# A change to a kernel

A Trainium2 kernel in Tile. Each change is traced through the code before it is run; then its result is given, and at the end why.

## The inputs

From the reference program:

~~~python
kernel_name = 'mk_macaron_d2_jaxref_r8_c251b0'
~~~

The reference program's inputs, by name, type and shape:

~~~text
L0_attn_hidden_states: float32 [4, 512, 128]
L0_attn_wq: float32 [128, 1024]
L0_attn_wk: float32 [128, 1024]
L0_attn_wv: float32 [128, 1024]
L0_attn_wo: float32 [1024, 128]
L0_attn_rel_emb: float32 [32, 16]
L0_ffn_W_r: float32 [128, 128]
L0_ffn_W_k: float32 [128, 128]
L0_ffn_W_v: float32 [128, 128]
L0_ffn_mu_r: float32 [128]
L0_ffn_mu_k: float32 [128]
L1_attn_Wz: float32 [128, 128]
L1_attn_bz: float32 [128]
L1_attn_Wh: float32 [128, 128]
L1_attn_bh: float32 [128]
L1_attn_gamma: float32 [128]
L1_attn_beta: float32 [128]
L1_ffn_wqkv: float32 [2, 128, 1536]
L1_ffn_q_scale: float32 [2, 64]
L1_ffn_k_scale: float32 [2, 64]
L1_ffn_wo: float32 [2, 512, 128]
L1_ffn_ln_g: float32 [2, 128]
L1_ffn_ln_b: float32 [2, 128]
L1_ffn_w1: float32 [2, 128, 682]
L1_ffn_b1: float32 [2, 682]
L1_ffn_w2: float32 [2, 341, 128]
L1_ffn_b2: float32 [2, 128]
~~~

## The kernel

This version passes the check below. Lines that stand in the diff are not repeated here, as marked.

~~~python
from contextlib import ExitStack
import concourse.bass as bass
import concourse.tile as tile
from concourse import mybir
from concourse._compat import with_exitstack
FP = mybir.dt.float32
AF = mybir.ActivationFunctionType
ALU = mybir.AluOpType
AX = mybir.AxisListType
PSUM = bass.MemoryType.PSUM
DRAM = bass.MemoryType.DRAM
P = 128
B, T, D = 4, 512, 128
NT = T // P
EPS = 1e-5
H0, DK = 16, 64
NB, MAXD = 32, 128
NPAIR0 = H0 // 2
NREL = 2 * T - 1
WW = 2 * T - P
DEPTH, H1, DH, WIN = 2, 8, 64, 64
INNER = H1 * DH
HID = 341
NHC = 3
KEYS = 2 * WIN
DX = DH + 1
QK_SCALE = 8.0
NEG = -1.0e30
BIG = 3.0e38
V_MUR, V_MUK, V_BZ, V_BH = 0, 1, 2, 3
V_LNG, V_LNB, V_B1A, V_B1G = 4, 6, 8, 14
V_B2, V_GAMMA, V_BETA = 20, 22, 23
NVEC = 24
R_QK = 0
NROW = R_QK + DEPTH * 2 * 2 * DH
@with_exitstack
def tile_macaron(ctx: ExitStack, tc: tile.TileContext, i: dict, out: bass.AP):
    nc = tc.nc
    const = ctx.enter_context(tc.tile_pool(name="const", bufs=1))
    psA = ctx.enter_context(tc.tile_pool(name="psA", bufs=2, space=PSUM))
    psS = ctx.enter_context(tc.tile_pool(name="psS", bufs=4, space=PSUM))
    small = ctx.enter_context(tc.tile_pool(name="small", bufs=4))
    dram = ctx.enter_context(tc.tile_pool(name="dram", bufs=1, space=DRAM))
    def cload(name, shape, src, eng=None):
# ... lines 45 to 53 stand in the diff
    w_k = cload("w_k", [D, D], i["L0_ffn_W_k"], nc.scalar)
# ... lines 55 to 202 stand in the diff
        return h, ((slice(0, 64), slice(0, T)), (slice(64, 128), slice(1, T + 1)))
    def local_layer(pool, lane, l, box):
        wqkv, wo, w1, w2 = wqkv_sb[l], wo1_sb[l], w1_sb[l], w2_sb[l]
        cs, sn = cos_sb[l], sin_sb[l]
        h = box[0]
        kT, va, vo = lane
        half = DH // 2
        qT = pool.tile([P, H1 // 2, T], FP, tag="qT", name="qT")
        oT = qT
        us, es = {}, {}
        def rotate(t):
            pq = psA.tile([P, 2, INNER], FP, tag="A", name="pq")
            for g in range(2):
                nc.tensor.matmul(
                    pq[:, g, :], lhsT=h[:, t * P : (t + 1) * P],
                    rhs=wqkv[:, g * INNER : (g + 1) * INNER], start=True, stop=True,
                )
            p4 = pq.rearrange("p g (h d) -> p g h d", d=DH)
            sq = pool.tile([P, 2 * INNER], FP, tag="w", name="sq", bufs=3)
            nc.scalar.activation(sq, pq.rearrange("p g c -> p (g c)"), AF.Square)
            u = pool.tile([P, 2 * INNER], FP, tag="u", name="u", bufs=3)
            w = pool.tile([P, 2 * INNER], FP, tag="w", name="w", bufs=3)
            u4 = u.rearrange("p (g h d) -> p g h d", g=2, d=DH)
            w4 = w.rearrange("p (g h d) -> p g h d", g=2, d=DH)
            ct = cs[:, t].unsqueeze(2).to_broadcast([P, 2, H1, DH])
            st = sn[:, t].unsqueeze(2).to_broadcast([P, 2, H1, DH])
            nc.vector.tensor_tensor(u4, p4, ct, ALU.mult)
            nc.vector.tensor_tensor(w4[..., :half], p4[..., half:], st[..., :half], ALU.mult)
# ... lines 231 to 239 stand in the diff
                u3, u3, rn.unsqueeze(2).to_broadcast([P, 2 * H1, DH]), ALU.mult
            )
            us[t] = u
        def values(t):
            pv = psS.tile([P, H1, DH], FP, tag="S", name="pv")
            nc.tensor.matmul(
                pv, lhsT=h[:, t * P : (t + 1) * P], rhs=wqkv[:, 2 * INNER :], start=True, stop=True
            )
            nc.scalar.copy(va[:, t, :, :DH], pv)
        def turn(t):
            u = us.pop(t)
            for g in range(2):
                ptp = psS.tile([P, H1 // 2, P], FP, tag="S", name="ptp")
                for pr in range(H1 // 2):
                    c = g * INNER + pr * P
                    nc.tensor.transpose(ptp[:, pr, :], u[:, c : c + P], ident)
                if g == 0:
                    nc.scalar.copy(qT[:, :, t * P : (t + 1) * P], ptp)
                else:
                    nc.scalar.copy(kT[:, :, WIN + t * P : WIN + (t + 1) * P], ptp)
        def soften(t):
            sc = psA.tile([P, 2, H1 // 2, KEYS], FP, tag="A", name="sc")
            for pr in range(H1 // 2):
                for blk in range(2):
                    q0 = t * P + blk * WIN
                    for j in range(2):
                        hp = slice(j * DH, (j + 1) * DH)
                        nc.tensor.matmul(
                            sc[blk * WIN : (blk + 1) * WIN, j, pr, :], lhsT=qT[hp, pr, q0 : q0 + WIN],
                            rhs=kT[hp, pr, q0 : q0 + KEYS], start=True, stop=True,
                        )
            e = pool.tile([P, H1, KEYS], FP, tag="e", name="e", bufs=3)
            mask = mask_sb[:, 0 if t == 0 else 1, :].unsqueeze(1).to_broadcast([P, H1, KEYS])
            nc.vector.tensor_tensor(e, sc.rearrange("p j r k -> p (j r) k"), mask, ALU.add)
            mx = small.tile([P, H1], FP, tag="mx", name="mx")
            nc.vector.tensor_reduce(mx, e, AX.X, ALU.max)
# ... lines 276 to 282 stand in the diff
            pT = pool.tile([P, H1, P], FP, tag="pT", name="pT")
            for j in range(2):
                ptp = psS.tile([P, H1 // 2, P], FP, tag="S", name="ptp")
                for pr in range(H1 // 2):
                    nc.tensor.transpose(ptp[:, pr, :], e[:, j * (H1 // 2) + pr, :], ident)
                nc.scalar.copy(pT[:, j * (H1 // 2) : (j + 1) * (H1 // 2), :], ptp)
            o = pool.tile([P, H1, DH], FP, tag="o", name="o")
            for r in range(2):
                po = psS.tile([P, H1 // 2, DX], FP, tag="S", name="po")
                for hh in range(H1 // 2):
                    hd = r * (H1 // 2) + hh
                    for blk in range(2):
                        nc.tensor.matmul(
                            po[blk * WIN : (blk + 1) * WIN, hh, :],
                            lhsT=pT[:, (hd % 2) * (H1 // 2) + hd // 2, blk * WIN : (blk + 1) * WIN],
                            rhs=(va if blk else vo)[:, t, hd, :], start=True, stop=True,
                        )
                rc = small.tile([P, H1 // 2, 1], FP, tag="rc", name="rc")
                nc.vector.reciprocal(rc, po[:, :, DH:])
                nc.vector.tensor_tensor(
                    o[:, r * (H1 // 2) : (r + 1) * (H1 // 2), :], po[:, :, :DH],
                    rc.to_broadcast([P, H1 // 2, DH]), ALU.mult,
                )
            of = o.rearrange("p h d -> p (h d)")
            ptp = psS.tile([P, H1 // 2, P], FP, tag="S", name="pto")
            for pr in range(H1 // 2):
                nc.tensor.transpose(ptp[:, pr, :], of[:, pr * P : (pr + 1) * P], ident)
            nc.scalar.copy(oT[:, :, t * P : (t + 1) * P], ptp)
        for t in range(NT):
            values(t)
            rotate(t)
            if t == NT - 1:
                nc.sync.dma_start(out=vo[64:128], in_=va[0:64])
                nc.sync.dma_start(out=vo[0:64, 1:], in_=va[64:128, : NT - 1])
            if t > 0:
                turn(t - 1)
                soften(t - 1)
            yield
        turn(NT - 1)
        soften(NT - 1)
        yield
        for t in range(NT):
            weigh(t)
            yield
        pj = psS.tile([P, T], FP, tag="S", name="pj")
        for pr in range(H1 // 2):
            nc.tensor.matmul(
                pj, lhsT=wo[:, pr, :], rhs=oT[:, pr, :], start=(pr == 0), stop=(pr == H1 // 2 - 1)
            )
        h2, parts = shifted(pool, "h2")
        for rows_, cols in parts:
            nc.vector.tensor_tensor(h2[rows_, cols], pj[rows_, :], h[rows_, cols], ALU.add)
        yield
        xc, rs = centred(pool, h2[:, :T])
        hn = pool.tile([P, T], FP, tag="hn", name="hn")
        nc.gpsimd.tensor_tensor(hn, xc, rs, ALU.mult)
        yield
        hid = pool.tile([P, NHC, T], FP, tag="hid", name="hid", bufs=1)
        for c in range(NHC):
            n = min(P, HID - c * P)
            pag = psA.tile([P, 2, T], FP, tag="A", name="pag")
            for g in range(2):
# ... lines 345 to 351 stand in the diff
        yield
        pf = psS.tile([P, T], FP, tag="S", name="pf")
        for c in range(NHC):
            n = min(P, HID - c * P)
            nc.tensor.matmul(
                pf, lhsT=w2[:n, c, :], rhs=hid[:n, c, :], start=(c == 0), stop=(c == NHC - 1)
            )
        h3, parts = shifted(pool, "h")
        for rows_, cols in parts:
            nc.vector.scalar_tensor_tensor(
                h3[rows_, cols], pf[rows_, :], vecs[rows_, V_B2 + l : V_B2 + l + 1], h2[rows_, cols],
                ALU.add, ALU.add,
            )
        box[0] = h3
        yield
    def local_stage(pool, lane, b):
        xT = xTs[b]
        xc, rs = centred(pool, xT)
        h, parts = shifted(pool, "h")
        for rows_, cols in parts:
            nc.gpsimd.tensor_tensor(h[rows_, cols], xc[rows_, :], rs[rows_, :], ALU.mult)
        yield
        box = [h]
        for l in range(DEPTH):
            yield from local_layer(pool, lane, l, box)
        for rows_, cols in parts:
            nc.vector.scalar_tensor_tensor(
                xT[rows_, :], box[0][rows_, cols], 0.5, xT[rows_, :], ALU.mult, ALU.add
            )
        yield
    def recurrence(pool, b):
        xT = xTs[b]
        xc, rs = centred(pool, xT)
        y = pool.tile([P, T], FP, tag="hn", name="y")
        nc.gpsimd.tensor_tensor(y, xc, rs, ALU.mult)
        pzh = psA.tile([P, 2, T], FP, tag="A", name="pzh")
# ... lines 388 to 398 stand in the diff
        nc.gpsimd.tensor_tensor(z, z, ra, ALU.mult)
        yield
        hT = pool.tile([P, T], FP, tag="ge", name="hT")
        nc.vector.tensor_tensor_scan(hT, co, z, 0.0, ALU.mult, ALU.add)
        nc.vector.scalar_tensor_tensor(xT, y, vec(V_BETA), xT, ALU.add, ALU.add)
        yield
        xc, rs = centred(pool, hT)
# ... lines 406 to 435 stand in the diff
            nc.scalar.dma_start(out=rel, in_=i["L0_attn_rel_emb"])
            onehot = rpool.tile([NB, NREL], FP, tag="onehot", name="onehot")
            nc.scalar.dma_start(out=onehot, in_=i["onehot"])
            trow = rpool.tile([H0, NREL], FP, tag="trow", name="trow")
            prel = psA.tile([P, 2, T], FP, tag="A", name="prel")
            nc.tensor.matmul(prel[:H0, 0, :], lhsT=rel, rhs=onehot[:, :T], start=True, stop=True)
            nc.tensor.matmul(prel[:H0, 1, : T - 1], lhsT=rel, rhs=onehot[:, T:], start=True, stop=True)
            nc.scalar.copy(trow[:, :T], prel[:H0, 0, :])
            nc.scalar.copy(trow[:, T:], prel[:H0, 1, : T - 1])
            nc.sync.dma_start(out=tdram, in_=trow)
        rows = l0w.tile([P, NROW], FP, tag="rows", name="rows")
        nc.scalar.dma_start(out=rows, in_=i["rows"].partition_broadcast(P))
        wqkv_sb, wo1_sb, w1_sb, w2_sb, cos_sb, sin_sb = [], [], [], [], [], []
        for l in range(DEPTH):
            wqkv_sb.append(cload(f"wqkv{l}", [D, 3 * INNER], i["L1_ffn_wqkv"][l]))
            wo1_sb.append(
                cload(f"wo{l}", [P, H1 // 2, D], i["L1_ffn_wo"][l].rearrange("(c p) d -> p c d", p=P))
            )
            w1_sb.append(cload(f"w1{l}", [D, 2 * HID], i["L1_ffn_w1"][l]))
            t = const.tile([P, NHC, D], FP, tag=f"w2{l}", name=f"w2{l}")
            nf = HID // P
            nc.sync.dma_start(
                out=t[:, :nf, :], in_=i["L1_ffn_w2"][l, : nf * P].rearrange("(c p) d -> p c d", p=P)
            )
            nc.sync.dma_start(out=t[: HID - nf * P, nf, :], in_=i["L1_ffn_w2"][l, nf * P :])
# ... lines 461 to 474 stand in the diff
            for tab, which in ((cos_sb[l], 0), (sin_sb[l], 1)):
                c0 = R_QK + (2 * l + which) * 2 * DH
                sc = rows[:, c0 : c0 + 2 * DH].unsqueeze(1).to_broadcast([P, NT, 2 * DH])
                tf = tab.rearrange("p n g d -> p n (g d)")
                nc.gpsimd.tensor_tensor(tf, tf, sc, ALU.mult)
        b1_sb = const.tile([P, DEPTH, 2, NHC], FP, tag="b1", name="b1")
        for l in range(DEPTH):
            pb = psS.tile([P, 2, NHC], FP, tag="S", name="pb")
            for g in range(2):
                for c in range(NHC):
                    n = min(P, HID - c * P)
                    c0 = g * HID + c * P
                    nc.tensor.matmul(
                        pb[:n, g, c : c + 1], lhsT=w1_sb[l][:, c0 : c0 + n], rhs=vec(V_LNB + l),
                        start=True, stop=True,
                    )
                    v0 = (V_B1G if g else V_B1A) + l * NHC + c
                    nc.vector.tensor_tensor(
# ... lines 493 to 525 stand in the diff
            nc.gpsimd.memset(kT[:, :, 0:WIN], 0.0)
            va = pool.tile([P, NT, H1, DX], FP, tag=f"va{n}", name="va", bufs=1)
            nc.gpsimd.memset(va[:, :, :, DH:], 1.0)
            vo = pool.tile([P, NT, H1, DX], FP, tag=f"vo{n}", name="vo", bufs=1)
            nc.gpsimd.memset(vo[0:64, 0], 0.0)
# ... lines 531 to 543 stand in the diff
    ident = np.eye(P, dtype=f4)
    flip = np.ascontiguousarray(ident[::-1])
    rel = np.arange(-(T - 1), T)
    far = np.abs(rel)
    start = np.array([8, 12, 16, 23, 32, 46, 64, 91])
    bucket = np.where(far < 8, far, 7 + (far[:, None] >= start).sum(1)) + np.where(rel > 0, NB // 2, 0)
    onehot = (np.arange(NB)[:, None] == bucket).astype(f4)
    p, c = np.arange(P)[:, None] % WIN, np.arange(KEYS)[None, :]
    seen = (c >= p) & (c <= p + WIN)
    first = seen & ((c >= WIN) | (np.arange(P)[:, None] >= WIN))
    mask = np.stack([first, seen], axis=1)
    mask = np.where(mask, f4(0.0), f4(NEG)).astype(f4)
    half = np.arange(0, DH, 2, dtype=f4)
    inv = (f4(1.0) / f4(10000.0) ** (half / f4(DH))).astype(f4)
    t = np.arange(T, dtype=f4)
    freqs = (t[:, None] * inv[None, :]).astype(f4).astype(np.float64)
    base = ((half + f4(0.4 * DH)) / f4(1.4 * DH)).astype(np.float64)
    scale = base[None, :] ** (((t - T // 2) / f4(WIN // 2)).astype(np.float64)[:, None])
    def table(a, signed):
        q, k = QK_SCALE * a * scale, a / scale
        both = np.stack([np.concatenate([-v if signed else v, v], axis=1) for v in (q, k)], axis=1)
        return np.ascontiguousarray(both.reshape(NT, P, 2, DH).transpose(1, 0, 2, 3).astype(f4))
    return {
        "ident": ident, "flip": flip, "onehot": onehot, "mask": mask,
        "cos": table(np.cos(freqs), False), "sin": table(np.sin(freqs), True),
    }
_WEIGHTS = [
    "L0_attn_wq", "L0_attn_wk", "L0_attn_wv", "L0_attn_wo", "L0_attn_rel_emb",
    "L1_attn_Wz", "L1_attn_Wh", "L1_ffn_wqkv", "L1_ffn_wo", "L1_ffn_w1", "L1_ffn_w2",
]
def _packed(inputs):
    import numpy as np
    vecs = np.zeros((P, NVEC), np.float32)
    vecs[:, V_MUR], vecs[:, V_MUK] = inputs["L0_ffn_mu_r"], inputs["L0_ffn_mu_k"]
    vecs[:, V_BZ], vecs[:, V_BH] = inputs["L1_attn_bz"], inputs["L1_attn_bh"]
    for l in range(DEPTH):
        vecs[:, V_B2 + l] = inputs["L1_ffn_b2"][l]
        vecs[:, V_LNG + l], vecs[:, V_LNB + l] = inputs["L1_ffn_ln_g"][l], inputs["L1_ffn_ln_b"][l]
        for c in range(NHC):
            n = min(P, HID - c * P)
            b1 = inputs["L1_ffn_b1"][l]
            vecs[:n, V_B1A + l * NHC + c] = b1[c * P : c * P + n]
            vecs[:n, V_B1G + l * NHC + c] = b1[HID + c * P : HID + c * P + n]
    vecs[:, V_GAMMA], vecs[:, V_BETA] = inputs["L1_attn_gamma"], inputs["L1_attn_beta"]
    parts = []
    for l in range(DEPTH):
        q, k = inputs["L1_ffn_q_scale"][l], inputs["L1_ffn_k_scale"][l]
        half = DH // 2
        parts += [q, k, q[half:], q[:half], k[half:], k[:half]]
    return {"vecs": vecs, "rows": np.concatenate(parts).astype(np.float32)}
def kernel(**inputs):
    import numpy as _np
    import concourse.bacc as _bacc
    import concourse.tile as _tile
    from concourse import mybir as _mybir
    from concourse.bass_utils import run_bass_kernel_spmd as _run
    inputs = {k: _np.asarray(v) for k, v in inputs.items()}
    sent = {"x": inputs["L0_attn_hidden_states"]}
    sent |= {k: inputs[k] for k in _WEIGHTS} | _packed(inputs) | _constants()
    sent |= {k: inputs[k].T for k in ("L0_ffn_W_r", "L0_ffn_W_k", "L0_ffn_W_v")}
    nc = _bacc.Bacc("TRN2", target_bir_lowering=False, num_devices=1)
    arrays, args = {}, {}
    for name, a in sent.items():
        a = _np.ascontiguousarray(a)
        arrays[f"in_{name}_dram"] = a
        args[name] = nc.dram_tensor(
            f"in_{name}_dram", a.shape, _mybir.dt.from_np(a.dtype), kind="ExternalInput"
        ).ap()
    out = nc.dram_tensor("out_0_dram", (B, T, D), FP, kind="ExternalOutput").ap()
    with _tile.TileContext(nc) as tc:
        tile_macaron(tc, args, out)
    r = _run(nc, [arrays], core_ids=[0])
    return r.results[0]["out_0_dram"]
~~~

## The check

Each version is built for the chip and then run in the instruction-level simulator with its race detector on. The run must end, and the outputs must be finite and agree with the reference within bounds. A version can fail by a data race, a semaphore race, a deadlock, NaN or inf, wrong values, a read of memory that it has not written, or a refusal by the build. The simulator fills memory that was never written with NaN and refuses most reads of bytes that still belong to an earlier tile. Tile gives a tile its slot at its first write; tiles of one tag take their slots in the order in which the code first writes them, while other ready work may be reordered; a deadlock over slots is found when the kernel is built.

## Change 1, to the kernel above

~~~diff
--- before.py
+++ after.py
@@ -45,9 +45,7 @@
         t = const.tile(shape, FP, tag=name, name=name)
         (eng or nc.sync).dma_start(out=t, in_=src)
         return t
-    x = const.tile([P, B, NT, D], FP, tag="x", name="x")
-    for b in range(B):
-        nc.sync.dma_start(out=x[:, b], in_=i["x"][b].rearrange("(n p) d -> p n d", p=P))
+    xTs = [const.tile([P, T], FP, tag=f"xT{b}", name="xT") for b in range(B)]
     ident = cload("ident", [P, P], i["ident"], nc.scalar)
     vecs = cload("vecs", [P, NVEC], i["vecs"], nc.scalar)
     w_r = cload("w_r", [D, D], i["L0_ffn_W_r"], nc.scalar)
@@ -55,148 +53,241 @@
     w_v = cload("w_v", [D, D], i["L0_ffn_W_v"], nc.scalar)
     eps = const.tile([P, 1], FP, tag="eps", name="eps")
     nc.gpsimd.memset(eps, EPS)
+    tiny = const.tile([P, 2], FP, tag="tiny", name="tiny")
+    nc.gpsimd.memset(tiny[:, 0:1], -1e-24)
+    nc.gpsimd.memset(tiny[:, 1:2], 1e-24)
+    ones_sb = const.tile([P, P], FP, tag="ones", name="ones")
+    nc.gpsimd.memset(ones_sb, 1.0 / D)
     def vec(col, n=P):
         return vecs[:n, col : col + 1]
-    def layernorm(src, dst):
-        st = small.tile([P, NT, nc.vector.BN_STATS_DIM], FP, tag="st", name="st")
-        mv = small.tile([P, NT, nc.vector.BN_AGGR_DIM], FP, tag="mv", name="mv")
-        for t in range(NT):
-            nc.vector.bn_stats(st[:, t, :], src[:, t, :])
-            nc.vector.bn_aggr(mv[:, t, :], st[:, t, :])
-        rstd = small.tile([P, NT], FP, tag="rstd", name="rstd")
-        nc.scalar.activation(rstd, mv[:, :, 1], AF.Sqrt, bias=eps)
-        nc.vector.reciprocal(rstd, rstd)
-        for t in range(NT):
-            nc.vector.tensor_scalar(
-                dst[:, t, :], src[:, t, :], mv[:, t, 0:1], rstd[:, t : t + 1], ALU.subtract, ALU.mult
-            )
-    def transposed(src):
-        pt = psS.tile([P, T], FP, tag="S", name="pt")
-        for t in range(NT):
-            nc.tensor.transpose(pt[:, t * P : (t + 1) * P], src[:, t, :], ident)
-        return pt
+    class Tables:
+        EXP_LN, GELU, SIGMOID = 6, 10, 2
+        def __init__(self):
+            self.set, self.load, self.users = None, None, []
+        @staticmethod
+        def after(ins, earlier):
+            tc.add_manual_dep(
+                ins, earlier.name,
+                mybir.DependencyInfo(mybir.DependencyClass.NoSync, mybir.DependencyReason.DATA),
+                reason="table",
+            )
+        def activation(self, which, *args, **kw):
+            if which != self.set:
+                load = nc.scalar.add_instruction(
+                    mybir.InstLoadActFuncSet(
+                        name=nc.get_next_instruction_name(), engine=mybir.EngineType.Activation,
+                        act_func_set_id=which,
+                    )
+                ).ins
+                for u in self.users:
+                    self.after(load, u)
+                self.set, self.load, self.users = which, load, []
+            ins = nc.scalar.activation(*args, **kw).ins
+            self.after(ins, self.load)
+            self.users.append(ins)
+    tables = Tables()
+    def act(*args, **kw):
+        func = args[2]
+        which = {AF.Gelu: Tables.GELU, AF.Sigmoid: Tables.SIGMOID}.get(func, Tables.EXP_LN)
+        tables.activation(which, *args, **kw)
+    def centred(pool, src, bufs=2):
+        pm = psS.tile([P, T], FP, tag="S", name="pm")
+        nc.tensor.matmul(pm, lhsT=ones_sb, rhs=src, start=True, stop=True)
+        xc = pool.tile([P, T], FP, tag="xc", name="xc", bufs=bufs)
+        nc.vector.scalar_tensor_tensor(xc, pm, -1.0, src, ALU.mult, ALU.add)
+        sq = pool.tile([P, T], FP, tag="hn", name="sqc", bufs=bufs)
+        nc.scalar.activation(sq, xc, AF.Square)
+        pv = psS.tile([P, T], FP, tag="S", name="pvar")
+        nc.tensor.matmul(pv, lhsT=ones_sb, rhs=sq, start=True, stop=True)
+        rs = pool.tile([P, T], FP, tag="rs", name="rs", bufs=bufs)
+        act(rs, pv, AF.Ln, bias=eps)
+        act(rs, rs, AF.Exp, scale=-0.5)
+        return xc, rs
     def rwkv(pool, b):
-        xb = x[:, b]
-        y = pool.tile([P, NT, D], FP, tag="y", name="y")
-        layernorm(xb, y)
-        pt = transposed(y)
+        xT = xTs[b]
+        xc, rs = centred(pool, xT)
         yT = pool.tile([P, T + 1], FP, tag="yT", name="yT")
         nc.gpsimd.memset(yT[:, 0:1], 0.0)
-        nc.scalar.copy(yT[:, 1:], pt)
+        nc.gpsimd.tensor_tensor(yT[:, 1:], xc, rs, ALU.mult)
+        yield
         diff = pool.tile([P, T], FP, tag="diff", name="diff")
         nc.gpsimd.tensor_tensor(diff, yT[:, 1:], yT[:, :T], ALU.subtract)
+        xk = pool.tile([P, T], FP, tag="xk", name="xk")
+        nc.vector.scalar_tensor_tensor(xk, diff, vec(V_MUK), yT[:, :T], ALU.mult, ALU.add)
         xr = pool.tile([P, T], FP, tag="xr", name="xr")
         nc.vector.scalar_tensor_tensor(xr, diff, vec(V_MUR), yT[:, :T], ALU.mult, ALU.add)
-        xk = pool.tile([P, T], FP, tag="xk", name="xk")
-        nc.vector.scalar_tensor_tensor(xk, diff, vec(V_MUK), yT[:, :T], ALU.mult, ALU.add)
         pk = psS.tile([P, T], FP, tag="S", name="pk")
         nc.tensor.matmul(pk, lhsT=w_k, rhs=xk, start=True, stop=True)
         kr = pool.tile([P, T], FP, tag="kr", name="kr")
         nc.scalar.activation(kr, pk, AF.Relu)
-        ka = pool.tile([P, T], FP, tag="ka", name="ka")
-        nc.gpsimd.tensor_tensor(ka, kr, kr, ALU.mult)
-        pr = psA.tile([P, 2, T], FP, tag="A", name="pr")
-        for t in range(NT):
-            s = slice(t * P, (t + 1) * P)
-            nc.tensor.matmul(pr[:, 0, s], lhsT=xr[:, s], rhs=w_r, start=True, stop=True)
-        for t in range(NT):
-            s = slice(t * P, (t + 1) * P)
-            nc.tensor.matmul(pr[:, 1, s], lhsT=ka[:, s], rhs=w_v, start=True, stop=True)
+        nc.gpsimd.tensor_tensor(kr, kr, kr, ALU.mult)
+        pr = psS.tile([P, T], FP, tag="S", name="pr")
+        nc.tensor.matmul(pr, lhsT=w_r, rhs=xr, start=True, stop=True)
         r = pool.tile([P, T], FP, tag="r", name="r")
-        nc.scalar.activation(r, pr[:, 0, :], AF.Sigmoid)
-        m = pool.tile([P, T], FP, tag="m", name="m")
-        nc.vector.tensor_tensor(m, pr[:, 1, :], r, ALU.mult)
-        xf = xb.rearrange("p n d -> p (n d)")
-        nc.vector.scalar_tensor_tensor(xf, m, 0.5, xf, ALU.mult, ALU.add)
-    def attention(pool, w, b, bias):
-        wq, wk, wv, wo = w
-        xb = x[:, b]
-        y = pool.tile([P, NT, D], FP, tag="y", name="y", bufs=1)
-        layernorm(xb, y)
-        pt = transposed(y)
-        yT = pool.tile([P, T], FP, tag="yT", name="yT")
-        nc.scalar.copy(yT, pt)
-        v = pool.tile([P, NT, H0 * DK], FP, tag="v", name="v", bufs=1)
-        for t in range(NT):
-            pv = psA.tile([P, 2, T], FP, tag="A", name="pv")
+        act(r, pr, AF.Sigmoid)
+        yield
+        pv = psS.tile([P, T], FP, tag="S", name="pv")
+        nc.tensor.matmul(pv, lhsT=w_v, rhs=kr, start=True, stop=True)
+        nc.vector.tensor_tensor(r, pv, r, ALU.mult)
+        nc.vector.scalar_tensor_tensor(xT, r, 0.5, xT, ALU.mult, ALU.add)
+        yield
+    def together(runs):
+        turn, runs = 0, list(runs)
+        while runs:
+            for r in list(runs):
+                if turn >= r[1] and next(r[0], "end") == "end":
+                    runs.remove(r)
+            turn += 1
+    def pe(ins):
+        return tc.keep_in_program_order(ins)
+    def attention(pool, wo, tdram):
+        AHEAD = 3
+        units = [(pr, b) for pr in range(NPAIR0) for b in range(B)]
+        yTs, oTs, ws, biases, qkTs, vs, es, pTs = {}, {}, {}, {}, {}, {}, {}, {}
+        flip = pool.tile([P, P], FP, tag="flip", name="flip", bufs=1)
+        nc.scalar.dma_start(out=flip, in_=i["flip"])
+        def prepare(b):
+            xc, rs = centred(pool, xTs[b], 1)
+            yTs[b] = pool.tile([P, T], FP, tag=f"yT{b}", name="yT", bufs=1)
+            nc.gpsimd.tensor_tensor(yTs[b], xc, rs, ALU.mult)
+            oTs[b] = pool.tile([P, NPAIR0, T], FP, tag=f"oT{b}", name="oT", bufs=1)
+        def shear_load(pr):
+            c = slice(pr * P, (pr + 1) * P)
+            ws[pr] = pool.tile([P, 3, P], FP, tag="w", name="w")
+            for g, name in enumerate(("wq", "wk", "wv")):
+                nc.sync.dma_start(out=ws[pr][:, g, :], in_=i["L0_attn_" + name][:, c])
+            us = []
+            for j in range(2):
+                u = pool.tile([P, WW], FP, tag="u", name="u", bufs=3)
+                nc.sync.dma_start(
+                    out=u,
+                    in_=bass.AP(tdram.tensor, tdram.offset + (2 * pr + j) * NREL, [[1, P], [1, WW]]),
+                )
+                us.append(u)
+            return us
+        def shear(pr, j, u):
+            if j == 0:
+                biases[pr] = pool.tile([P, 2, WW], FP, tag="bias", name="bias")
+            pu = psA.tile([P, 2, T], FP, tag="A", name="pu")
             for g in range(2):
-                nc.tensor.matmul(
-                    pv[:, g, :], lhsT=yT[:, t * P : (t + 1) * P], rhs=wv[:, g * T : (g + 1) * T],
+                s = slice(g * WW // 2, (g + 1) * WW // 2)
+                pe(nc.tensor.matmul(pu[:, g, : WW // 2], lhsT=flip, rhs=u[:, s], start=True, stop=True))
+            nc.scalar.copy(
+                biases[pr][:, j, :].rearrange("p (g c) -> p g c", g=2), pu[:, :, : WW // 2]
+            )
+        def project(n):
+            pr, b = units[n]
+            pqk = psA.tile([P, 2, T], FP, tag="A", name="pqk")
+            pe(nc.tensor.matmul(pqk[:, 0, :], lhsT=ws[pr][:, 0, :], rhs=yTs[b], start=True, stop=True))
+            pe(nc.tensor.matmul(pqk[:, 1, :], lhsT=ws[pr][:, 1, :], rhs=yTs[b], start=True, stop=True))
+            qkTs[n] = pool.tile([P, 2, T], FP, tag="qkT", name="qkT")
+            nc.vector.tensor_copy(qkTs[n][:, 0, :], pqk[:, 0, :])
+            nc.scalar.copy(qkTs[n][:, 1, :], pqk[:, 1, :])
+        def values(n):
+            pr, b = units[n]
+            pv = psS.tile([P, NT, P], FP, tag="S", name="pv")
+            for t in range(NT):
+                pe(nc.tensor.matmul(
+                    pv[:, t, :], lhsT=yTs[b][:, t * P : (t + 1) * P], rhs=ws[pr][:, 2, :],
                     start=True, stop=True,
+                ))
+            vs[n] = pool.tile([P, NT, P], FP, tag="v", name="v", bufs=3)
+            nc.scalar.copy(vs[n], pv)
+        def scores(s):
+            n, q = divmod(s, NT)
+            pr, b = units[n]
+            qkT, bias = qkTs[n], biases[pr]
+            sc = psA.tile([P, 2, T], FP, tag="A", name="sc")
+            for j in range(2):
+                hp = slice(j * DK, (j + 1) * DK)
+                pe(nc.tensor.matmul(
+                    sc[:, j, :], lhsT=qkT[hp, 0, q * P : (q + 1) * P], rhs=qkT[hp, 1, :],
+                    start=True, stop=True,
+                ))
+            e = pool.tile([P, 2, T], FP, tag="e", name="e", bufs=AHEAD + 1)
+            nmx = small.tile([P, 2], FP, tag="nmx", name="nmx")
+            sm = small.tile([P, 2], FP, tag="sm", name="sm")
+            off = T - P - q * P
+            for j in range(2):
+                nc.vector.tensor_tensor_reduce(
+                    out=e[:, j, :], in0=sc[:, j, :], in1=bias[:, j, off : off + T],
+                    scale=-1.0, scalar=BIG, op0=ALU.add, op1=ALU.min, accum_out=nmx[:, j : j + 1],
                 )
-            nc.scalar.copy(v[:, t, :], pv.rearrange("p g c -> p (g c)"))
-        oT = pool.tile([P, NPAIR0, T], FP, tag="oT", name="oT", bufs=1)
-        for pr in range(NPAIR0):
-            c = slice(pr * P, (pr + 1) * P)
-            pqk = psA.tile([P, 2, T], FP, tag="A", name="pqk")
-            nc.tensor.matmul(pqk[:, 0, :], lhsT=wq[:, c], rhs=yT, start=True, stop=True)
-            nc.tensor.matmul(pqk[:, 1, :], lhsT=wk[:, c], rhs=yT, start=True, stop=True)
-            qkT = pool.tile([P, 2, T], FP, tag="qkT", name="qkT")
-            nc.vector.tensor_copy(qkT[:, 0, :], pqk[:, 0, :])
-            nc.scalar.copy(qkT[:, 1, :], pqk[:, 1, :])
-            pT = [pool.tile([P, NT, T], FP, tag="pT", name="pT", bufs=3) for _ in range(2)]
-            for q in range(NT):
-                sc = psA.tile([P, 2, T], FP, tag="A", name="sc")
+                act(
+                    e[:, j, :], e[:, j, :], AF.Exp, bias=nmx[:, j : j + 1], scale=-1.0,
+                    accum_out=sm[:, j : j + 1],
+                )
+            nc.vector.reciprocal(sm, sm)
+            nc.gpsimd.tensor_tensor(e, e, sm.unsqueeze(2).to_broadcast([P, 2, T]), ALU.mult)
+            es[s] = e
+        def turn(s):
+            n, q = divmod(s, NT)
+            e, hf = es.pop(s), q // 2
+            if q % 2 == 0:
+                pTs[n, hf] = pool.tile([P, 2, NT, 2 * P], FP, tag="pT", name="pT", bufs=2)
+            for j in range(2):
+                ptp = psS.tile([P, NT, P], FP, tag="S", name="ptp")
+                for k in range(NT):
+                    pe(nc.tensor.transpose(ptp[:, k, :], e[:, j, k * P : (k + 1) * P], ident))
+                dst = pTs[n, hf][:, j, :, (q % 2) * P : (q % 2 + 1) * P]
+                if j == 0:
+                    nc.vector.tensor_copy(dst, ptp)
+                else:
+                    nc.scalar.copy(dst, ptp)
+        def weigh(n, hf):
+            pr, b = units[n]
+            pT = pTs.pop((n, hf))
+            po = psS.tile([P, 2 * P], FP, tag="S", name="po")
+            for k in range(NT):
                 for j in range(2):
-                    hp = slice(j * DK, (j + 1) * DK)
-                    nc.tensor.matmul(
-                        sc[:, j, :], lhsT=qkT[hp, 0, q * P : (q + 1) * P], rhs=qkT[hp, 1, :],
-                        start=True, stop=True,
-                    )
-                e = pool.tile([P, 2, T], FP, tag="e", name="e", bufs=3)
-                nmx = small.tile([P, 2], FP, tag="nmx", name="nmx")
-                sm = small.tile([P, 2], FP, tag="sm", name="sm")
-                off = T - P - q * P
-                for j in range(2):
-                    nc.vector.tensor_tensor_reduce(
-                        out=e[:, j, :], in0=sc[:, j, :], in1=bias[:, 2 * pr + j, off : off + T],
-                        scale=-1.0, scalar=BIG, op0=ALU.add, op1=ALU.min, accum_out=nmx[:, j : j + 1],
-                    )
-                    nc.scalar.activation(
-                        e[:, j, :], e[:, j, :], AF.Exp, bias=nmx[:, j : j + 1], scale=-1.0,
-                        accum_out=sm[:, j : j + 1],
-                    )
-                nc.vector.reciprocal(sm, sm)
-                nc.gpsimd.tensor_tensor(e, e, sm.unsqueeze(2).to_broadcast([P, 2, T]), ALU.mult)
-                for j in range(2):
-                    ptp = psS.tile([P, NT, P], FP, tag="S", name="ptp")
-                    for k in range(NT):
-                        nc.tensor.transpose(ptp[:, k, :], e[:, j, k * P : (k + 1) * P], ident)
-                    dst = pT[j][:, :, q * P : (q + 1) * P]
-                    if j == 0:
-                        nc.vector.tensor_copy(dst, ptp)
-                    else:
-                        nc.scalar.copy(dst, ptp)
-            po = psS.tile([P, T], FP, tag="S", name="po")
-            for j in range(2):
-                h = 2 * pr + j
-                for k in range(NT):
-                    nc.tensor.matmul(
-                        po[j * DK : (j + 1) * DK, :], lhsT=v[:, k, h * DK : (h + 1) * DK],
-                        rhs=pT[j][:, k, :], start=(k == 0), stop=(k == NT - 1),
-                    )
-            nc.vector.tensor_copy(oT[:, pr, :], po)
-        pj = psS.tile([P, NT, D], FP, tag="S", name="pj")
-        for t in range(NT):
+                    pe(nc.tensor.matmul(
+                        po[j * DK : (j + 1) * DK, :], lhsT=vs[n][:, k, j * DK : (j + 1) * DK],
+                        rhs=pT[:, j, k, :], start=(k == 0), stop=(k == NT - 1),
+                    ))
+            nc.vector.tensor_copy(oTs[b][:, pr, hf * 2 * P : (hf + 1) * 2 * P], po)
+        def finish(b):
+            pj = psS.tile([P, T], FP, tag="S", name="pj")
             for pr in range(NPAIR0):
-                nc.tensor.matmul(
-                    pj[:, t, :], lhsT=oT[:, pr, t * P : (t + 1) * P], rhs=wo[:, pr, :],
-                    start=(pr == 0), stop=(pr == NPAIR0 - 1),
-                )
-        nc.vector.tensor_tensor(xb, pj, xb, ALU.add)
-    def centred(pool, src):
-        pm = psS.tile([P, T], FP, tag="S", name="pm")
-        nc.tensor.matmul(pm, lhsT=ones_sb, rhs=src, start=True, stop=True)
-        xc = pool.tile([P, T], FP, tag="xc", name="xc")
-        nc.vector.scalar_tensor_tensor(xc, pm, -1.0, src, ALU.mult, ALU.add)
-        sq = pool.tile([P, T], FP, tag="hn", name="sqc")
-        nc.scalar.activation(sq, xc, AF.Square)
-        pv = psS.tile([P, T], FP, tag="S", name="pvar")
-        nc.tensor.matmul(pv, lhsT=ones_sb, rhs=sq, start=True, stop=True)
-        rs = pool.tile([P, T], FP, tag="rs", name="rs")
-        nc.scalar.activation(rs, pv, AF.Ln, bias=eps)
-        nc.scalar.activation(rs, rs, AF.Exp, scale=-0.5)
-        return xc, rs
+                pe(nc.tensor.matmul(
+                    pj, lhsT=wo[:, pr, :], rhs=oTs[b][:, pr, :], start=(pr == 0),
+                    stop=(pr == NPAIR0 - 1),
+                ))
+            nc.vector.tensor_tensor(xTs[b], pj, xTs[b], ALU.add)
+        us = shear_load(0)
+        for j in range(2):
+            shear(0, j, us[j])
+        us = shear_load(1)
+        prepare(0)
+        project(0)
+        values(0)
+        for s in range(AHEAD):
+            scores(s)
+        for s in range(len(units) * NT):
+            n, q = divmod(s, NT)
+            pr, b = units[n]
+            more = n + 1 < len(units)
+            if q == 0 and more:
+                if n < B - 1:
+                    prepare(n + 1)
+                project(n + 1)
+            if s + AHEAD < len(units) * NT:
+                scores(s + AHEAD)
+            turn(s)
+            if q == 0 and n > 0:
+                weigh(n - 1, 1)
+                if n - 1 >= len(units) - B:
+                    finish(units[n - 1][1])
+            if q == 1 and b == B - 2 and pr + 1 < NPAIR0:
+                shear(pr + 1, 0, us[0])
+            if q == 3 and b == B - 2 and pr + 1 < NPAIR0:
+                shear(pr + 1, 1, us[1])
+                us = shear_load(pr + 2) if pr + 2 < NPAIR0 else None
+            if q == 2:
+                weigh(n, 0)
+                if more:
+                    values(n + 1)
+        weigh(len(units) - 1, 1)
+        finish(B - 1)
     def shifted(pool, name):
         h = pool.tile([P, T + 1], FP, tag=name, name=name)
         nc.gpsimd.memset(h[64:128, 0:1], 0.0)
@@ -231,9 +322,9 @@
             nc.vector.tensor_tensor(w4[..., half:], p4[..., :half], st[..., half:], ALU.mult)
             rn = small.tile([P, 2 * H1], FP, tag="rn", name="rn")
             nc.vector.tensor_reduce(rn, sq.rearrange("p (h d) -> p h d", d=DH), AX.X, ALU.add)
-            nc.vector.tensor_scalar(rn, rn, 1e-24, None, ALU.max)
-            nc.scalar.activation(rn, rn, AF.Ln)
-            nc.scalar.activation(rn, rn, AF.Exp, scale=-0.5)
+            nc.scalar.activation(rn, rn, AF.Relu, bias=tiny[:, 0:1])
+            act(rn, rn, AF.Ln, bias=tiny[:, 1:2])
+            act(rn, rn, AF.Exp, scale=-0.5)
             nc.gpsimd.tensor_tensor(u, u, w, ALU.add)
             u3 = u.rearrange("p (h d) -> p h d", d=DH)
             nc.gpsimd.tensor_tensor(
@@ -276,7 +367,7 @@
             nc.gpsimd.tensor_tensor(
                 e, e, mx.unsqueeze(2).to_broadcast([P, H1, KEYS]), ALU.subtract
             )
-            nc.scalar.activation(e, e, AF.Exp)
+            act(e, e, AF.Exp)
             es[t] = e
         def weigh(t):
             e = es.pop(t)
@@ -345,7 +436,7 @@
                 c0 = g * HID + c * P
                 nc.tensor.matmul(pag[:n, g, :], lhsT=w1[:, c0 : c0 + n], rhs=hn, start=True, stop=True)
             ge = pool.tile([P, T], FP, tag="ge", name="ge")
-            nc.scalar.activation(ge[:n], pag[:n, 1, :], AF.Gelu, bias=b1_sb[:n, l, 1, c : c + 1])
+            act(ge[:n], pag[:n, 1, :], AF.Gelu, bias=b1_sb[:n, l, 1, c : c + 1])
             nc.vector.scalar_tensor_tensor(
                 hid[:n, c, :], pag[:n, 0, :], b1_sb[:n, l, 0, c : c + 1], ge[:n], ALU.add, ALU.mult
             )
@@ -388,11 +479,11 @@
         nc.tensor.matmul(pzh[:, 0, :], lhsT=w_z, rhs=y, start=True, stop=True)
         nc.tensor.matmul(pzh[:, 1, :], lhsT=w_h, rhs=y, start=True, stop=True)
         co = pool.tile([P, T], FP, tag="o", name="co")
-        nc.scalar.activation(co, pzh[:, 0, :], AF.Sigmoid, bias=nbz, scale=-1.0)
+        act(co, pzh[:, 0, :], AF.Sigmoid, bias=nbz, scale=-1.0)
         z = pool.tile([P, T], FP, tag="z", name="z", bufs=1)
-        nc.scalar.activation(z, pzh[:, 0, :], AF.Sigmoid, bias=vec(V_BZ))
+        act(z, pzh[:, 0, :], AF.Sigmoid, bias=vec(V_BZ))
         sg = pool.tile([P, T], FP, tag="sg", name="sg", bufs=1)
-        nc.scalar.activation(sg, pzh[:, 1, :], AF.Sigmoid, bias=vec(V_BH))
+        act(sg, pzh[:, 1, :], AF.Sigmoid, bias=vec(V_BH))
         ra = pool.tile([P, T], FP, tag="ra", name="ra", bufs=1)
         nc.vector.tensor_scalar(ra, pzh[:, 1, :], vec(V_BH), 0.0, ALU.add, ALU.max)
         nc.vector.scalar_tensor_tensor(ra, sg, 0.5, ra, ALU.min, ALU.add)
@@ -406,30 +497,26 @@
         nc.gpsimd.tensor_tensor(hT, xc, rs, ALU.mult)
         nc.vector.scalar_tensor_tensor(xT, hT, vec(V_GAMMA), xT, ALU.mult, ALU.add)
         yield
-    def enter(b):
-        pt = transposed(x[:, b])
-        nc.scalar.copy(xTs[b], pt)
-    def leave(b):
+    def leave(pool, b):
         pt = psS.tile([P, NT, D], FP, tag="S", name="pt")
         for t in range(NT):
             nc.tensor.transpose(pt[:, t, :], xTs[b][:, t * P : (t + 1) * P], ident)
-        nc.scalar.copy(x[:, b], pt)
-        nc.sync.dma_start(out=out[b].rearrange("(n p) d -> p n d", p=P), in_=x[:, b])
+        y = pool.tile([P, NT, D], FP, tag="hn", name="y")
+        nc.scalar.copy(y, pt)
+        nc.sync.dma_start(out=out[b].rearrange("(n p) d -> p n d", p=P), in_=y)
     def late(pool, lane, b):
-        enter(b)
         yield from local_stage(pool, lane, b)
         yield from recurrence(pool, b)
         yield from local_stage(pool, lane, b)
-        leave(b)
+        leave(pool, b)
     with tc.tile_pool(name="l0w", bufs=1) as l0w:
-        w0 = []
-        for n in ("wq", "wk", "wv"):
-            t = l0w.tile([D, H0 * DK], FP, tag=n, name=n)
-            nc.sync.dma_start(out=t, in_=i["L0_attn_" + n])
-            w0.append(t)
-        t = l0w.tile([P, NPAIR0, D], FP, tag="wo", name="wo")
-        nc.sync.dma_start(out=t, in_=i["L0_attn_wo"].rearrange("(c p) d -> p c d", p=P))
-        w0.append(t)
+        xin = tc.tile_pool(name="xin", bufs=1)
+        xpool = xin.__enter__()
+        xs = [xpool.tile([P, NT, D], FP, tag=f"x{b}", name="x") for b in range(B)]
+        for b in range(B):
+            nc.sync.dma_start(out=xs[b], in_=i["x"][b].rearrange("(n p) d -> p n d", p=P))
+        wo0 = l0w.tile([P, NPAIR0, D], FP, tag="wo", name="wo")
+        nc.sync.dma_start(out=wo0, in_=i["L0_attn_wo"].rearrange("(c p) d -> p c d", p=P))
         tdram = dram.tile([H0, NREL], FP, tag="tdram", name="tdram")
         with tc.tile_pool(name="rel", bufs=1) as rpool:
             rel = rpool.tile([NB, H0], FP, tag="rel", name="rel")
@@ -461,14 +548,17 @@
             w2_sb.append(t)
             cos_sb.append(cload(f"cos{l}", [P, NT, 2, DH], i["cos"], nc.scalar))
             sin_sb.append(cload(f"sin{l}", [P, NT, 2, DH], i["sin"], nc.scalar))
-        ones_sb = const.tile([P, P], FP, tag="ones", name="ones")
-        nc.gpsimd.memset(ones_sb, 1.0 / D)
         mask_sb = cload("mask", [P, 2, KEYS], i["mask"], nc.scalar)
         w_z = cload("w_z", [D, D], i["L1_attn_Wz"], nc.scalar)
         w_h = cload("w_h", [D, D], i["L1_attn_Wh"], nc.scalar)
         with tc.tile_pool(name="rwkv1", bufs=2) as pool:
             for b in range(B):
-                rwkv(pool, b)
+                pt = psS.tile([P, T], FP, tag="S", name="pt")
+                for t in range(NT):
+                    nc.tensor.transpose(pt[:, t * P : (t + 1) * P], xs[b][:, t, :], ident)
+                nc.scalar.copy(xTs[b], pt)
+            together((rwkv(pool, b), 0) for b in range(B))
+        xin.__exit__(None, None, None)
         nbz = const.tile([P, 1], FP, tag="nbz", name="nbz")
         nc.vector.tensor_scalar(nbz, vec(V_BZ), -1.0, None, ALU.mult)
         for l in range(DEPTH):
@@ -493,33 +583,11 @@
                         b1_sb[:n, l, g, c : c + 1], pb[:n, g, c : c + 1], vec(v0, n), ALU.add
                     )
             nc.vector.tensor_scalar(w1_sb[l], w1_sb[l], vec(V_LNG + l), None, ALU.mult)
-        with tc.tile_pool(name="bias", bufs=1) as bpool:
-            bias = bpool.tile([P, H0, WW], FP, tag="bias", name="bias")
-            with tc.tile_pool(name="shear", bufs=3) as pool:
-                flip = pool.tile([P, P], FP, tag="flip", name="flip", bufs=1)
-                nc.scalar.dma_start(out=flip, in_=i["flip"])
-                for h in range(H0):
-                    u = pool.tile([P, WW], FP, tag="u", name="u")
-                    nc.sync.dma_start(
-                        out=u, in_=bass.AP(tdram.tensor, tdram.offset + h * NREL, [[1, P], [1, WW]])
-                    )
-                    pu = psA.tile([P, 2, T], FP, tag="A", name="pu")
-                    for g in range(2):
-                        s = slice(g * WW // 2, (g + 1) * WW // 2)
-                        nc.tensor.matmul(
-                            pu[:, g, : WW // 2], lhsT=flip, rhs=u[:, s], start=True, stop=True
-                        )
-                    nc.scalar.copy(
-                        bias[:, h, :].rearrange("p (g c) -> p g c", g=2), pu[:, :, : WW // 2]
-                    )
-            with tc.tile_pool(name="attn", bufs=2) as pool:
-                for b in range(B):
-                    attention(pool, w0, b, bias)
+        with tc.tile_pool(name="attn", bufs=2) as pool:
+            attention(pool, wo0, tdram)
     with tc.tile_pool(name="rwkv2", bufs=2) as pool:
-        for b in range(B):
-            rwkv(pool, b)
+        together((rwkv(pool, b), 0) for b in range(B))
     with tc.tile_pool(name="late", bufs=2) as pool:
-        xTs = [pool.tile([P, T], FP, tag=f"xT{b}", name="xT", bufs=1) for b in range(B)]
         lanes = []
         for n in range(2):
             kT = pool.tile([P, H1 // 2, WIN + T], FP, tag=f"kT{n}", name="kT", bufs=1)
@@ -531,13 +599,7 @@
             lanes.append((kT, va, vo))
         LAG = 6
         for b0 in range(0, B, 2):
-            going = [(late(pool, lanes[n], b0 + n), n * LAG) for n in range(2)]
-            step = 0
-            while going:
-                for g in list(going):
-                    if step >= g[1] and next(g[0], "end") == "end":
-                        going.remove(g)
-                step += 1
+            together((late(pool, lanes[n], b0 + n), n * LAG) for n in range(2))
 def _constants():
     import numpy as np
     f4 = np.float32
~~~

### Trace

1. Hunks in order.
- H1: `x` is removed. Four const tiles `xT{b}` [128,512] are declared.
- H2: adds `tiny`, moves `ones_sb` up, and adds `Tables`/`act` with NoSync edges on ScalarE. `centred` gains `bufs`. `rwkv` becomes a transposed-layout generator with tags xc, hn, rs, yT, diff, xk, xr, kr, r and psS tag S. Adds `together` and `pe`. `attention` is pipelined with tags w, u, bias, qkT, v, e, pT, yT{b}, oT{b}.
- H3: the clamp on `rn` becomes Relu plus Ln with `tiny` biases.
- H4 to H6: activations go through `act`.
- H7: `enter` is removed, `leave` uses tag hn, pool `xin` is opened, `wo0` is loaded.
- H8: transposes into `xTs`, four `rwkv` runs interleaved in a pool of `bufs=2`, `xin` closed.
- H9 and H10: the bias pool is removed, rwkv2 is interleaved, the late loop uses `together`.

2. First writes. `xTs[b]` is written by `nc.scalar.copy(xTs[b], pt)` before any `centred` reads it. `tiny` and `ones_sb` are memset at the top. `xin` opens after `l0w` and closes after `rwkv1` exits, so the pools nest. With `enter` gone, `late` reads `xTs` as rwkv2 left it. No read precedes its write.

3. `together((rwkv(pool, b), 0) for b in range(B))` runs four generators with two slots per tag. Program order:
- Turn 0, b=0..3: pm, xc, sqc, pvar, `act(rs, Ln)`, `act(rs, Exp)`, yT memset, yT multiply.
- Turn 1, b=0..3: diff, xk, xr, pk, kr, pr, `act(r, pr, AF.Sigmoid)`.
- Turn 2, b=0..3: pv, `r = pv*r`, update of `xT`.

Three tags cross a yield: yT (turn 0 to 1), and kr and r (turn 1 to 2). Each has four tiles on two slots, so the third tile waits for a release traced later. Whether that closes a cycle is tested tag by tag.

4. Tag yT. yT2's memset needs yT0 released, which needs diff0, xk0 and xr0. These depend only on yT0 and on free slots of their own tags. Ready work may be reordered, so they can go ahead of yT2.
- xc2 needs xc0 released by the yT0 multiply, which is free. xc3 needs xc1, and rs2, rs3 need rs0, rs1. The yT0 and yT1 multiplies release all of these without any Sigmoid.
- The Sigmoid load waits on `self.users`, which are the eight Ln/Exp of rs0..rs3. PSUM tag S has 4 slots and turn 0 writes pm0, pvar0, ..., pm3, pvar3 in order. Each is released by xc or by Ln, all within turn 0.

The load is therefore reachable and yT closes no cycle.

5. Tags kr, r and S together. After turn 0 the first writes of tag S come in code order: pk0, pr0, pk1, pr1, pk2, pr2, pk3, pr3, pv0, pv1, pv2, pv3.
- pk0 is released by the Relu into kr0 (kr slot 1 of 2). pr0 is released by the Sigmoid into r0.
- pk1 and pr1 are released into kr1 and r1. Both kr slots and both r slots are now held.
- pk2 takes an S slot. Its reader `nc.scalar.activation(kr, pk, AF.Relu)` writes kr2, which needs kr0 released. The last reader of kr0 is `nc.tensor.matmul(pv, lhsT=w_v, rhs=kr, ...)`, that is pv0.
- pr2 takes the second S slot. Its reader writes r2, which needs r0 released by `tensor_tensor(r, pv, r)` and the `xT` update. Both come after pv0.
- pk3 needs xk3 from yT3. yT3 takes yT1's slot, freed by diff1, xk1 and xr1. xk3 takes xk1's slot, freed by pk1. So pk3 is written, takes the third S slot and waits on kr3.
- pr3 likewise takes the fourth S slot and waits on r3.
- pv0 is first written after pr3 in the order of tag S and needs a fifth slot.

The four slots hold pk2, pr2, pk3, pr3. Each is released only through kr2, r2, kr3 or r3, and each of those needs pv0 or pv1.

6. Can something break the cycle? pv0 cannot take a slot before pk2, because tiles of one tag are first written in code order. `bufs=4` on psS and `bufs=2` on `rwkv1` are printed, and the kr and r calls carry no `bufs` override. The in-place `tensor_tensor(kr, kr, kr)` removed the `ka` tile, so kr stays live until pv. The chain pv0 → S slot → pk2 release → kr2 slot → kr0 release → pv0 is closed on every schedule. rwkv2 has the same shape.

7. rwkv values. `matmul(pr, lhsT=w_r, rhs=xr)` gives w_r.T @ xr, the transpose of the earlier xr.T @ w_r. The same holds for w_v. The residual is added into `xT`. The layout agrees.

8. Attention slots.
- e has 4 slots. The prologue writes e0..e2, s=0 writes e3 and then `turn(0)` frees e0.
- qkT has 2 slots. `project(n+1)` at q=0 needs qkT(n-1), last read by scores(4n-1), issued at s=4n-4.
- pT has 2 slots. (n,0) is written at q=0 while (n-1,1) is live, and (n-1,0) was weighed at the earlier q=2. (n,1) at q=2 needs (n-1,1), weighed at q=0.
- w has 2 slots. `shear_load(pr+2)` at unit (pr,2), q=3 needs ws[pr]. Its last reads are `project` (q=0) and `values` (q=2) for unit (pr,3), both already traced.
- bias[pr+1] is finished at b=2, q=3 and first read by scores(s+3) at unit (pr,3), q=1.
- `finish` fires for n-1 = 28, 29, 30 and once after the loop, each after that unit's `weigh(.,1)`.

All of these close.

9. PSUM in `weigh`. `po` interleaves two groups, on partitions 0..63 and 64..127, each with `start=(k == 0)`. The Trainium skill, PSUM — Partial Sum Buffer, states that a first matmul clears bits only over the quadrants it writes and that groups in different quadrants of one bank are independent. The j=1 start leaves j=0's bits set, so the sums hold.

10. SBUF in attention, KiB per partition. Const is about 46: xT 8, wqkv 12, wo 4, w1 5.3, w2 3, cos/sin 8, small items about 6. l0w is about 6. attn is about 158: xc/hn/rs 6, yT 8, oT 64, w 3, u 10.5, bias 14, qkT 8, v 6, e 16, pT 16, flip 0.5, which re-adds to 152. The total is near 204 against about 208. The printed tiles in bytes are attn 155,648, l0w 4,096 + 2,048, and const 8,192 + 12,288 + 4,096 + 5,456 + 3,072 + 8,192 + 1,024 + 3,584 + about 200 = 46,104. With `small` under 1,500 the sum is about 209,400 against about 212,800, which fits.

11. H3. Relu(x − 1e-24) + 1e-24 equals max(x, 1e-24), with SBUF pointer biases on ScalarE. The definitions of `InstLoadActFuncSet` and `keep_in_program_order` are not printed. In `late`, the NoSync edges follow trace order, and the hn tile in `leave` is the same size as the tag.

12. Weighing. The slot cycle of steps 5 and 6 is certain, lies in the first compute phase and is found when the kernel is built. A refusal over the hand-placed table loads or over space is only possible, and nothing printed shows one. The forecast is a deadlock over PSUM tag S and the kr and r slots in `rwkv1`.

Verdict before the run: it deadlocks (chance of passing: 6 in 100).

### Result

The version deadlocked.

~~~text
DeadlockException: Deadlock detected!
Tile kr_279 (needed by I-280, InstActivation from kernel.py::122) is waiting for a slot of tag 'kr' (without tag= or offset=, a tile's tag is its name) of pool 'rwkv1' (bufs=2); all of that tag's slots are held by kr_248, kr_264.
Tile r_284 (needed by I-285, InstActivation from kernel.py::85) is waiting for a slot of tag 'r' (without tag= or offset=, a tile's tag is its name) of pool 'rwkv1' (bufs=2); all of that tag's slots are held by r_253, r_269.
Tile pv_301 (needed by I-302, InstMatmult from kernel.py::130) is waiting for a slot of tag 'S' of pool 'psS' (bufs=4); all of that tag's slots are held by pk_277, pk_292, pr_282, pr_297.
If the tiles on a line above must be live at the same time, raise bufs= for their tag or give some of them another tag.
  line 675, in kernel: with _tile.TileContext(nc) as tc:
~~~

## Why change 1 failed

Another version passed the same check. Against the failing version:

~~~diff
--- before.py
+++ after.py
@@ -90,7 +90,7 @@
         func = args[2]
         which = {AF.Gelu: Tables.GELU, AF.Sigmoid: Tables.SIGMOID}.get(func, Tables.EXP_LN)
         tables.activation(which, *args, **kw)
-    def centred(pool, src, bufs=2):
+    def centred(pool, src, bufs=None):
         pm = psS.tile([P, T], FP, tag="S", name="pm")
         nc.tensor.matmul(pm, lhsT=ones_sb, rhs=src, start=True, stop=True)
         xc = pool.tile([P, T], FP, tag="xc", name="xc", bufs=bufs)
@@ -551,7 +551,7 @@
         mask_sb = cload("mask", [P, 2, KEYS], i["mask"], nc.scalar)
         w_z = cload("w_z", [D, D], i["L1_attn_Wz"], nc.scalar)
         w_h = cload("w_h", [D, D], i["L1_attn_Wh"], nc.scalar)
-        with tc.tile_pool(name="rwkv1", bufs=2) as pool:
+        with tc.tile_pool(name="rwkv1", bufs=4) as pool:
             for b in range(B):
                 pt = psS.tile([P, T], FP, tag="S", name="pt")
                 for t in range(NT):
@@ -585,7 +585,7 @@
             nc.vector.tensor_scalar(w1_sb[l], w1_sb[l], vec(V_LNG + l), None, ALU.mult)
         with tc.tile_pool(name="attn", bufs=2) as pool:
             attention(pool, wo0, tdram)
-    with tc.tile_pool(name="rwkv2", bufs=2) as pool:
+    with tc.tile_pool(name="rwkv2", bufs=4) as pool:
         together((rwkv(pool, b), 0) for b in range(B))
     with tc.tile_pool(name="late", bufs=2) as pool:
         lanes = []
~~~

The order comes from the check: tiles of one tag are first written in code order. A slot is freed only after all accesses to its tile, which for `kr`, `r`, `pk` and `pr` here end with its last read.

`together((rwkv(pool, b), 0) for b in range(B))` runs four batches in `rwkv1` with `bufs=2`. `kr` and `r` live across the second `yield`; their releases come with or after `nc.tensor.matmul(pv, lhsT=w_v, rhs=kr, ...)`. Tag `S` is written pk, pr for all four batches before any pv. Batches 0 and 1 fill both slots of each tag (kr_248, kr_264; r_253, r_269). Batch 2's kr_279 and r_284 wait, so pk_277 and pr_282 stay unread; batch 3's pk_292 and pr_297 take the other two of the four `psS` slots. pv_301 finds none, and it alone could free kr_248. The batch numbers follow from the id order.

The earlier kernel had the same `bufs=2` and `bufs=4`; `for b in range(B): rwkv(pool, b)` finished each batch before the next.

The repair sets `bufs=4` on `rwkv1`, one slot per batch, so each Relu and Sigmoid drains its bank: a cure. `rwkv2` has the same code and gets the same change; its deadlock alone was not run.

On a chip. The build stops while the instructions are being ordered, so no program exists and nothing reaches a chip.

The trace in hindsight. Steps 5 and 6 decided it; the four holders of `S` and the full `kr` and `r` slots match the message. Step 10 has false figures: "attn is about 158" is 152 KiB, corrected in the same step; "small items about 6" is about 4.7 KiB (4,768 bytes), so "Const is about 46" is 45.0 KiB. The byte total near 209,400 stands. Step 10 counted only printed tiles, and step 11 rested on unprinted definitions. The passing version keeps the table loads and the attention pool, so the build accepts both, the attention slots of step 8 included, and the simulator passes steps 7 and 9. The message confirms step 4: batch 3's pk_292 and pr_297, which need batch 3's yT, already hold slots, so yT closed no cycle.

To carry over. When several generators are interleaved over one pool, count for each tag the tiles that live across a `yield` against `bufs`. Then check whether the blocked writers hold the PSUM slots that the releasing matmul needs.
